# A change to a kernel

A Trainium2 kernel in raw Bass. Each change is traced through the code before it is run; then its result is given, and at the end why.

## The inputs

The reference program's inputs, by name, type and shape:

~~~text
L0_attn_x: float32 [8, 512, 128]
L0_ffn_gate_weight: float32 [64, 128]
L0_ffn_e_bias: float32 [64]
L0_ffn_w1: float32 [64, 64, 128]
L0_ffn_w2: float32 [64, 128, 64]
L0_ffn_w3: float32 [64, 64, 128]
L0_ffn_shared_gate: float32 [128, 128]
L0_ffn_shared_up: float32 [128, 128]
L0_ffn_shared_down: float32 [128, 128]
~~~

## The kernel

This version passes the check below. Parts that the changes do not touch are left out, as marked.

~~~python
from contextlib import ExitStack
import concourse.bass as bass
from concourse import mybir
ALU = mybir.AluOpType
ACT = mybir.ActivationFunctionType
AX = mybir.AxisListType
F32 = mybir.dt.float32
BF16 = mybir.dt.bfloat16
I32 = mybir.dt.int32
U32 = mybir.dt.uint32
P = 128
BATCHES, TOKENS, DIM = 8, 512, 128
HEADS = 16
HD = DIM // HEADS
TILES = TOKENS // P
# ... lines 16 to 20 left out
EXPERTS, TOP, GROUPS, TOP_GROUPS = 64, 8, 8, 4
# ... lines 22 to 24 left out
FF = 64
SCALE = 2.5
NORM_EPS = 1e-5
ALL_TOKENS = BATCHES * TOKENS
REC = DIM + EXPERTS + 1
W_COL, TOK_COL = DIM, DIM + EXPERTS
SUMS = 4
ACC_ROWS = ALL_TOKENS + CAP
# ... lines 33 to 47 stand in the diff
PHASES = {"prologue": PREP_JOBS, "first": PREP_JOBS, "mid": list(SLOT_OF), "last": POST_JOBS, "epilogue": POST_JOBS}
RUNS = {"prologue": 1, "first": 1, "mid": BATCHES - 2, "last": 1, "epilogue": 1}
PREP_STEPS = ["high", "rest", "middle", "low", "square", "norms", "largest",
# ... lines 51 to 62 stand in the diff
    with ExitStack() as ctx:
        def sb(name, shape, dt=F32):
            return ctx.enter_context(nc.sbuf_tensor(name, shape, dt))
        def psum(name, shape, dt=F32):
            return ctx.enter_context(nc.psum_tensor(name, shape, dt))
        def sem(name):
            return ctx.enter_context(nc.semaphore(name))
        records = nc.dram_tensor("records", (SLOTS, REC), F32, kind="Internal").ap()
        sums = [nc.dram_tensor(f"sums{j}", (ACC_ROWS, DIM), F32, kind="Internal").ap() for j in range(SUMS)]
# ... lines 72 to 80 left out
        token = sb("token", [P, TILES])
# ... lines 82 to 88 left out
        w2n = sb("w2n", [P, EXPERTS, FF])
        X = sb("X", [P, BATCHES * TILES * DIM])
        V = sb("V", [P, TILES, HEADS, VCOLS])
        centred = sb("centred", [P, 3, TILES * DIM])
# ... lines 93 to 96 left out
        slow_flag = sb("slow_flag", [P, BATCHES], I32)
        neg_small = sb("neg_small", [P, 1])
        shift = sb("shift", [P, BATCHES])
        AK = sb("AK", [P, TILES, HEADS, HEAD_ROWS], BF16)
        AQ = sb("AQ", [P, TILES, HEADS, HEAD_ROWS], BF16)
        LR = sb("LR", [P, HEADS // 2, 2, TOKENS], BF16)
        E = sb("E", [P, 2, QUAD, 2, TOKENS])
        OT = sb("OT", [P, TOKENS])
        rden = sb("rden", [P, TILES, QUAD])
        O = sb("O", [P, TILES, DIM])
# ... lines 107 to 111 left out
        rstd0 = sb("rstd0", [P, TILES])
# ... lines 113 to 115 left out
        x1 = sb("x1", [P, TILES, DIM])
        x1T = sb("x1T", [P, TOKENS])
        eg = sb("eg", [P, TOKENS])
        sg = sb("sg", [P, TOKENS])
        hT = sb("hT", [P, TOKENS])
        el = sb("el", [P, TILES * EXPERTS])
        scores = sb("scores", [P, TILES * EXPERTS])
        sfc = sb("sfc", [P, TILES * EXPERTS])
        hi4 = sb("hi4", [P, 32, 4])
        lo4 = sb("lo4", [P, 32, 4])
        hi2 = sb("hi2", [P, 32, 2])
        t2 = sb("t2", [P, 32, 2])
        u2 = sb("u2", [P, 32, 2])
        lo2 = sb("lo2", [P, 32, 2])
        hi1 = sb("hi1", [P, 32])
        t1 = sb("t1", [P, 32])
        u1 = sb("u1", [P, 32])
# ... lines 133 to 141 left out
        mask = sb("mask", [P, TILES * EXPERTS])
        mask_b = sb("mask_b", [P, TILES, EXPERTS], BF16)
        wsel = sb("wsel", [P, TILES * EXPERTS])
        wsum = sb("wsum", [P, TILES])
        count = sb("count", [P, EXPERTS])
        pos = sb("pos", [P, TILES * EXPERTS])
# ... lines 148 to 151 left out
        rec = sb("rec", [P, TILES, REC])
# ... lines 153 to 157 left out
        eh = X[:, 4 * GROUP_OF * REC:4 * GROUP_OF * REC + 2 * GROUP_OF * FF].rearrange(
            "p (s i f) -> p s i f", s=2, i=GROUP_OF)
        xeT = free_f32[:, 0:2 * GROUP_OF * CAP].rearrange("p (s c) -> p s c", s=2)
        h = free_f32[:, 8 * CAP:8 * CAP + 8 * FF].rearrange("p (s f) -> p s f", s=2)
        ehT = free_f32[:, 8 * CAP + 8 * FF:12 * CAP + 8 * FF].rearrange("p (s c) -> p s c", s=2)
        ye = centred[:, 0:2, :].rearrange("p s (i d) -> p s i d", i=GROUP_OF)
        weight = sb("weight", [P, 4, GROUP_OF])
        number = sb("number", [P, 4, GROUP_OF])
        target = sb("target", [P, 2, GROUP_OF], U32)
        last_y = [O, x1]
# ... lines 168 to 174 left out
        S = psum("S", [P, 4, 512])
        PV = [psum(f"PV{o}", [P, 512]) for o in range(2)]
        M = [psum(f"M{o}", [P, 512]) for o in range(2)]
        Mb = [m[:, :].bitcast(BF16) for m in M]
# ... lines 179 to 183 left out
        small_ready = sem("small_ready")
# ... lines 185 to 187 left out
        written = [sem(f"written{o}") for o in range(2)]
        read = [sem(f"read{o}") for o in range(2)]
# ... lines 190 to 200 left out
        row_scored = sem("row_scored")
        row_read = sem("row_read")
        row_parts = sem("row_parts")
        post = sem("post")
# ... lines 205 to 210 stand in the diff
        x_turned = sem("x_turned")
        x_copied = sem("x_copied")
# ... lines 213 to 218 stand in the diff
        weighted = sem("weighted")
        taken = sem("taken")
        added = [sem(f"added{j}") for j in range(SUMS)]
        parts_loaded = [sem(f"parts_loaded{j}") for j in range(2)]
# ... lines 223 to 228 left out
        def wait(eng, s, value):
            if isinstance(value, int):
                if value > 0:
                    eng.wait_ge(s, value)
            else:
                eng.wait_ge(s, value)
                eng.sem_inc(carrier, 1)
        def jobs_before(phase, b, bank):
            n = 0
            for name, jobs in PHASES.items():
                here = sum(BANK[j] == bank for j in jobs)
# ... lines 240 to 242 left out
        def job(phase, b, name):
            bank = BANK[name]
            here = [j for j in PHASES[phase] if BANK[j] == bank]
            return bank, jobs_before(phase, b, bank) + here.index(name)
        epilogue_end = [jobs_before("epilogue", 0, o) + sum(BANK[j] == o for j in POST_JOBS) for o in range(2)]
        def prep_at(q, step):
            return q * len(PREP_STEPS) + PREP_STEPS.index(step) + 1
        def post_at(p, step):
            return p * len(POST_STEPS) + POST_STEPS.index(step) + 1
        def act_post_at(p, step):
            return p * len(ACT_POST_STEPS) + ACT_POST_STEPS.index(step) + 1
# ... lines 254 to 257 left out
        def tokens_of(t, q, i=0, n=TILES):
            return t[:, bass.ds(q * TILES * DIM + i * DIM, n * DIM)]
        def iterations(eng, body):
            body("first", 0)
            with eng.Fori(1, BATCHES - 1) as b:
# ... lines 263 to 266 left out
        def _(sp):
# ... lines 268 to 280 left out
            sp.wait_ge(small_ready, 3)
# ... lines 282 to 287 left out
            sp.dma_start(w13[0:FF, :, :], w1.rearrange("e f h -> f e h")).then_inc(weights_loaded, 16)
            sp.dma_start(w13[FF:P, :, :], w3.rearrange("e f h -> f e h")).then_inc(weights_loaded, 16)
            sp.dma_start(w2n[:, :, :], w2.rearrange("e h f -> h e f")).then_inc(weights_loaded, 16)
            sp.wait_ge(scattered, 16 * BATCHES * TILES * TOP)
# ... lines 292 to 305 left out
            for j in range(SUMS):
                sp.wait_ge(added[j], 16 * STEPS)
# ... lines 308 to 320 left out
            with sp.Fori(0, BATCHES // 2 - 1) as r:
# ... lines 322 to 324 left out
            for u in range(2):
                store(BATCHES - 2 + u, u)
            for u in range(2):
                sp.wait_ge(stored[u], 16 * BATCHES // 2)
        @block.gpsimd
        def _(pool):
            def fill(t, value):
                nc.gpsimd.memset(t, value).then_inc(setup, 1)
            fill(mean_w[:, :], 1.0 / TOKENS)
# ... lines 334 to 344 left out
            fill(blank[:, 0:TOK_COL], 0.0)
# ... lines 346 to 356 left out
            nc.gpsimd.memset(AK[:, :, :, ROWS:ROWS + PARTS], 1.0).then_inc(constants, 1)
            def reduce_all(q):
                wait(pool, prep, prep_at(q, "largest"))
# ... lines 360 to 365 stand in the diff
                        pool.indirect_dma_start(
                            records, bass.IndirectOffsetOnAxis(ap=index[:, i * TOP + k:i * TOP + k + 1], axis=0),
                            rec[:, i, :], None, bounds_check=SLOTS - 1, oob_is_err=False).then_inc(scattered, 16)
                wait(pool, scattered, 16 * TILES * TOP * (p + 1))
                pool.sem_inc(record_free, 1)
            def batch(phase, b):
                if phase != "last":
                    reduce_all(b + 1)
                if phase != "first":
# ... lines 375 to 380 stand in the diff
            pool.wait_ge(dram_blank, 16 * SUMS)
            def add_rows(s, u):
                wait(pool, weighted, s + 1)
                for j in range(SUMS):
                    if not isinstance(s, int) or s >= 1:
                        wait(pool, added[j], 16 * s)
                    pool.indirect_dma_start(
                        sums[j], bass.IndirectOffsetOnAxis(ap=target[:, u, j:j + 1], axis=0),
                        ye[:, u, j, :], None, bounds_check=ACC_ROWS - 1, oob_is_err=True,
                        compute_op=ALU.add).then_inc(added[j], 16)
            for s in range(2):
                add_rows(s, s)
            with pool.Fori(1, STEPS // 2) as r:
# ... lines 394 to 396 left out
        def _(pe):
            def begin(phase, b, name):
                bank, n = job(phase, b, name)
                wait(pe, read[bank], n)
                return bank
            def mean(phase, b, q):
                wait(pe, x_loaded, 16 * (q + 1))
                m = begin(phase, b, "mean")
                for i in range(TILES):
                    mm = pe.matmul(M[m][:, 0:DIM], mean_w[:, :], tokens_of(X, q, i, 1), start=i == 0, stop=i == TILES - 1)
                mm.then_inc(written[m], 1)
            def turn(phase, b, q, j):
# ... lines 409 to 411 left out
                for side, A in enumerate((AK, AQ)):
                    for i in range(TILES):
                        mm = pe.transpose(Mb[m][:, side * TOKENS + i * P:side * TOKENS + (i + 1) * P],
                                          A[:, i, 2 * j:2 * j + 2, :].rearrange("p a c -> p (a c)"), ident_b[:, :])
                mm.then_inc(written[m], 1)
            def xt(phase, b, p):
                wait(pe, post, post_at(p, "x1_3"))
                m = begin(phase, b, "xt")
                for i in range(TILES):
                    mm = pe.transpose(M[m][:, i * P:(i + 1) * P], x1[:, i, :], ident[:, :])
                mm.then_inc(written[m], 1)
            def xt_copied(phase, b):
                bank, n = job(phase, b, "xt")
                wait(pe, read[bank], n + 1)
            def gate(phase, b, p):
                xt_copied(phase, b)
                m = begin(phase, b, "gate")
                pe.matmul(M[m][:, :], small_T[:, 1, :], x1T[:, :], start=True, stop=True).then_inc(written[m], 1)
            def logits(phase, b, p):
# ... lines 431 to 434 left out
                mm.then_inc(written[m], 1)
            def up(phase, b, p):
                m = begin(phase, b, "up")
                pe.matmul(M[m][:, :], small_T[:, 2, :], x1T[:, :], start=True, stop=True).then_inc(written[m], 1)
            def down(phase, b, p):
                bank, n = job(phase, b, "up")
                wait(pe, read[bank], n + 1)
# ... lines 442 to 445 left out
                mm.then_inc(written[m], 1)
            def positions(phase, b, p):
                wait(pe, post, post_at(p, "maskb"))
# ... lines 449 to 454 left out
                mm.then_inc(written[m], 1)
            def totals(phase, b, p):
# ... lines 457 to 459 left out
                mm.then_inc(written[m], 1)
# ... lines 461 to 497 left out
            def row_maxima(b):
# ... lines 499 to 519 left out
                with pe.Else():
                    pe.sem_inc(row_scored, 24)
            def batch(phase, b):
                for o in range(2):
                    wait(pe, read[o], jobs_before(phase, b, o))
                wait(pe, prep, prep_at(b, "shift"))
                row_maxima(b)
                for slot in range(SLOTS_PER_BATCH):
# ... lines 528 to 532 left out
                    if slot == 0 and phase != "first":
                        turn_quad(b - 1, QUADS - 1)
                    if slot in (6, 10, 14):
                        turn_quad(b, (slot - 6) // 4)
                    for name, at in SLOT_OF.items():
                        if at == slot and name in PHASES[phase]:
# ... lines 539 to 542 left out
            mean("prologue", 0, 0)
# ... lines 544 to 551 left out
            pe.wait_ge(small_ready, 5)
            iterations(pe, batch)
            turn_quad(BATCHES - 1, QUADS - 1)
            for name in POST_JOBS:
                run_job("epilogue", BATCHES, name)
            pe.wait_ge(weights_loaded, 16 * 3)
            for n in range(WEIGHT_JOBS):
                bank = n % 2
                pe.wait_ge(read[bank], epilogue_end[bank] + n // 2)
                for i in range(4):
# ... lines 562 to 566 left out
                    mm = pe.transpose(M[bank][:, i * P:(i + 1) * P], src, ident[:, :])
                mm.then_inc(written[bank], 1)
            def turn_x(s, u):
                if not isinstance(s, int) or s >= 2:
                    wait(pe, x_copied, s - 1)
                wait(pe, slots_loaded, 16 * (s + 1))
                for i in range(GROUP_OF):
                    mm = pe.transpose(S[:, u % 2, i * CAP:(i + 1) * CAP], slots_in[:, u % 4, i * REC:i * REC + DIM],
                                      ident[:, :])
# ... lines 576 to 582 stand in the diff
                                   w13_flat[:, bass.ds((GROUP_OF * s + i) * P, P)], start=True, stop=True)
                mm.then_inc(up_done, 1)
# ... lines 585 to 591 stand in the diff
            def down_step(s, u):
                wait(pe, h_copied, s + 1)
                for r in range(2):
                    mm = pe.matmul(M[u % 2][:, 2 * r * DIM:(2 * r + 2) * DIM], ehT[:, u % 2, r * CAP:(r + 1) * CAP],
                                   w2bd_flat[:, bass.ds((2 * s + r) * 2 * DIM, 2 * DIM)], start=True, stop=True)
# ... lines 597 to 599 left out
            for o in range(2):
                pe.wait_ge(read[o], epilogue_end[o] + WEIGHT_JOBS // 2)
            pe.wait_ge(pv_read, QUADS * BATCHES)
            pe.wait_ge(exp_done, CHUNKS * BATCHES)
            def step(s, u):
                whole = not isinstance(s, int)
                if whole or s < STEPS:
                    turn_x(s, u)
                if whole or 0 <= s - 1 < STEPS:
                    up_step(s - 1, u - 1)
                if whole or 0 <= s - 2 < STEPS:
                    turn_h(s - 2, u - 2)
                if whole or 0 <= s - 3 < STEPS:
                    if whole or s - 3 >= 2:
                        wait(pe, weighted, s - 4)
                    down_step(s - 3, u - 3)
            for s in range(8):
                step(s, s)
            with pe.Fori(2, STEPS // 4) as r:
                for u in range(4):
                    step(4 * r + u, u + 4)
            for s in range(STEPS, STEPS + 3):
                step(s, s)
        @block.scalar
        def _(act):
            def norm_start(p):
                wait(act, post, post_at(p, "moments3"))
# ... lines 627 to 632 stand in the diff
                nc.scalar.activation(eg[:, :], M[bank][:, :], ACT.Exp, scale=-1.0).then_inc(act_post, 1)
            def exp_logits(phase, b, p):
                bank, n = job(phase, b, "logits")
                wait(act, written[bank], n + 1)
                nc.scalar.activation(el[:, :], M[bank][:, 0:TILES * EXPERTS], ACT.Exp, scale=-1.0
                                     ).then_inc(read[bank], 1)
            def copy_quad(b, g):
# ... lines 640 to 642 left out
                nc.scalar.copy(OT[:, :], PV[g % 2][:, :]).then_inc(quad_copied, 1)
            def batch(phase, b):
                wait(act, prep, prep_at(b, "shift"))
                for slot in range(SLOTS_PER_BATCH):
                    u = slot // 2
                    for i in range(2 * (slot % 2), 2 * (slot % 2) + 2):
# ... lines 649 to 651 left out
                        wait(act, scored, b * CHUNKS + n + 1)
                        nc.scalar.activation(E[:, u % 2, i, :, :], S[:, 2 * (n % 2):2 * (n % 2) + 2, :], ACT.Exp,
                                             bias=shift[:, bass.ds(b, 1)]).then_inc(exp_done, 1)
                        if slot == 0 and i == 0 and phase != "first":
# ... lines 656 to 661 stand in the diff
                        nc.scalar.copy(V[:, :, :, 0:HD],
                                       tokens_of(X, b).rearrange("p (i h d) -> p i h d", i=TILES, h=HEADS)
                                       ).then_inc(v_built, 1)
# ... lines 665 to 682 stand in the diff
                    nc.scalar.copy(w13[:, 4 * n:4 * n + 4, :], M[1][:, :].rearrange("p (a c) -> p a c", a=4)
                                   ).then_inc(read[1], 1)
                else:
                    r = 4 * (n - EXPERTS // 4)
                    act.wait_ge(w2_cleared, 1)
                    src = M[1][:, :].rearrange("p (a c) -> p a c", a=4)
                    nc.scalar.copy(w2bd[0:FF, r:r + 4, 0:DIM], src[0:FF, :, :])
                    nc.scalar.copy(w2bd[FF:P, r:r + 4, DIM:2 * DIM], src[FF:P, :, :]).then_inc(read[1], 1)
            def copy_x(s, u):
                wait(act, x_turned, s + 1)
                if not isinstance(s, int) or s >= 2:
                    wait(act, up_done, s - 1)
                nc.scalar.copy(xeT[:, u % 2, :], S[:, u % 2, :]).then_inc(x_copied, 1)
# ... lines 696 to 710 stand in the diff
                for u in range(2):
                    step(2 * r + u, u + 2)
            step(STEPS, STEPS)
            def last_norm(q, u):
                wait(act, summed, sum_at(q, "moments3"))
                nc.scalar.activation(last_log[:, u, :], last_moments[:, u, :, 1], ACT.Ln, bias=eps[:, :]).then_inc(act_fin, 1)
                wait(act, act_fin, 2 * q + 1)
                nc.scalar.activation(last_rstd0[:, u, :], last_log[:, u, :], ACT.Exp, scale=-0.5).then_inc(act_fin, 1)
            with act.Fori(0, BATCHES // 2) as r:
# ... lines 720 to 722 left out
        def _(dve):
            v = nc.vector
            def refine(step, after, ready, moments, rstd0, rstd):
                step("veps", v.tensor_scalar(veps[:, :], moments[:, :, 1], NORM_EPS, None, ALU.add))
                ready()
                step("r2", v.tensor_tensor(r2[:, :], rstd0, rstd0, ALU.mult))
# ... lines 729 to 731 left out
                step("corr", v.tensor_scalar(r2[:, :], r2[:, :], -0.5, 1.5, ALU.mult, ALU.add))
                after("corr")
                step("rstd", v.tensor_tensor(rstd, r2[:, :], rstd0, ALU.mult))
# ... lines 735 to 741 left out
            def leave(b, g):
                src = PV[g % 2][:, :].rearrange("p (i h c) -> p i h c", i=TILES, h=QUAD)
                wait(dve, quad_turned, QUADS * b + g + 1)
                wait(dve, pv_read, QUADS * b + g)
                v.reciprocal(rden[:, :, :], src[:, :, :, HD]).then_inc(pv_recip, 1)
                wait(dve, pv_recip, QUADS * b + g + 1)
                dst = O[:, :, g * QUAD * HD:(g + 1) * QUAD * HD].rearrange("p i (h d) -> p i h d", h=QUAD)
                v.tensor_tensor(dst, src[:, :, :, 0:HD], rden[:, :, :].unsqueeze(3).to_broadcast([P, TILES, QUAD, HD]),
                                ALU.mult).then_inc(pv_read, 1)
            def row_maxima(b):
                flag = dve.value_load(slow_flag[0:1, bass.ds(b, 1)], min_val=0, max_val=1)
                with dve.If(flag > 0):
                    for hd in range(HEADS):
                        wait(dve, row_scored, b * 24 + hd + 1)
                        v.tensor_reduce(row_max[:, hd, :], S[:, :, :], AX.X, ALU.max, negate=True).then_inc(row_read, 1)
# ... lines 757 to 768 left out
                    for q in range(HEADS // 2):
                        wait(dve, row_scored, b * 24 + HEADS + q + 1)
                        v.tensor_copy(LR[:, q, 1, :], Sb[:, 0:TOKENS]).then_inc(row_read, 1)
                    v.memset(AQ[:, :, :, ROWS:ROWS + PARTS], 0.0).then_inc(row_parts, 1)
                with dve.Else():
                    dve.sem_inc(row_read, 24)
                    dve.sem_inc(row_parts, 6)
            def operand(A, lo, hi):
                return A[:, :, :, lo:hi].rearrange("p i h c -> p (i h) c")
            def prep_parts(phase, b, q, step, after):
                bank, n = job(phase, b, "mean")
                wait(dve, written[bank], n + 1)
                wait(dve, x_loaded, 16 * (q + 1))
                v.tensor_tensor(xc[:, :].rearrange("p (i d) -> p i d", i=TILES),
                                tokens_of(X, q).rearrange("p (i d) -> p i d", i=TILES),
                                M[bank][:, 0:DIM].unsqueeze(1).to_broadcast([P, TILES, DIM]),
                                ALU.subtract).then_inc(read[bank], 1)
                wait(dve, read[bank], n + 1)
# ... lines 787 to 795 left out
            def prep_rows(step, after):
                step("square", v.tensor_tensor(square[:, :], xc[:, :], xc[:, :], ALU.mult))
                after("square")
                step("norms", v.tensor_reduce(norms[:, :], square[:, :].rearrange("p (g d) -> p g d", d=HD), AX.X, ALU.add))
# ... lines 800 to 818 left out
            def take_turned(phase, b, j):
                bank, n = job(phase, b, f"lr{j}")
                wait(dve, written[bank], n + 1)
                v.tensor_copy(LR[:, j, :, :].rearrange("p a t -> p (a t)"), Mb[bank]).then_inc(read[bank], 1)
# ... lines 823 to 825 left out
                def step(self, name, ins):
                    assert self.names[self.order] == name, (self.names[self.order], name)
                    self.order += 1
                    ins.then_inc(self.s, 1)
                def after(self, name):
                    wait(dve, self.s, self.base + self.names.index(name) + 1)
            def post_norm(p, t):
                t.step("y", v.tensor_tensor(O[:, :, :].rearrange("p i d -> p (i d)"), O[:, :, :].rearrange("p i d -> p (i d)"),
                                            tokens_of(X, p), ALU.add))
                t.after("y")
                moments_of(t.step, t.after, O, stats, moments)
            def post_x1(p, t):
                t.after("moments3")
                refine(t.step, t.after, lambda: wait(dve, act_post, act_post_at(p, "rstd0")),
                       moments, rstd0[:, :], rstd[:, :])
# ... lines 841 to 868 stand in the diff
                                              ALU.add))
                t.after("sfc")
                s8 = sfc[:, :].rearrange("p (g e) -> p g e", e=PER_GROUP)
                t.step("hi4", v.tensor_tensor(hi4[:, :, :], s8[:, :, 0:4], s8[:, :, 4:8], ALU.max))
                t.step("lo4", v.tensor_tensor(lo4[:, :, :], s8[:, :, 0:4], s8[:, :, 4:8], ALU.min))
                t.after("lo4")
                t.step("hi2", v.tensor_tensor(hi2[:, :, :], hi4[:, :, 0:2], hi4[:, :, 2:4], ALU.max))
                t.step("t2", v.tensor_tensor(t2[:, :, :], hi4[:, :, 0:2], hi4[:, :, 2:4], ALU.min))
                t.step("u2", v.tensor_tensor(u2[:, :, :], lo4[:, :, 0:2], lo4[:, :, 2:4], ALU.max))
                t.after("u2")
                t.step("lo2", v.tensor_tensor(lo2[:, :, :], t2[:, :, :], u2[:, :, :], ALU.max))
                t.step("hi1", v.tensor_tensor(hi1[:, :], hi2[:, :, 0], hi2[:, :, 1], ALU.max))
                t.step("t1", v.tensor_tensor(t1[:, :], hi2[:, :, 0], hi2[:, :, 1], ALU.min))
                t.after("lo2")
                t.step("u1", v.tensor_tensor(u1[:, :], lo2[:, :, 0], lo2[:, :, 1], ALU.max))
                t.after("u1")
                t.step("lo1", v.tensor_tensor(lo1[:, :], t1[:, :], u1[:, :], ALU.max))
                t.after("lo1")
                t.step("gs", v.tensor_tensor(gs[:, :, :].rearrange("p i g -> p (i g)"), hi1[:, :], lo1[:, :], ALU.add))
# ... lines 888 to 899 left out
                t.step("rank", v.tensor_reduce(rank[:, :], gt[:, :, :, :].rearrange("p i a c -> p (i a) c"), AX.X, ALU.add))
                t.after("rank")
                t.step("keep", v.tensor_scalar(keep[:, :], rank[:, :], float(TOP_GROUPS), None, ALU.is_lt))
# ... lines 903 to 906 left out
                t.step("tmp0", v.tensor_scalar(tmp[:, :], tmp[:, :], 0.0, None, ALU.add))
# ... lines 908 to 914 left out
                t.step("mask", v.tensor_tensor(mask[:, :], left[:, :], tmp[:, :], ALU.not_equal))
                t.after("mask")
                t.step("maskb", v.tensor_copy(mask_b[:, :, :].rearrange("p i e -> p (i e)"), mask[:, :]))
            def post_shared_out(phase, b, p):
                bank, n = job(phase, b, "down")
                wait(dve, written[bank], n + 1)
                v.tensor_tensor(tokens_of(Z, p), M[bank][:, :], x1[:, :, :].rearrange("p i d -> p (i d)"), ALU.add
                                ).then_inc(read[bank], 1)
            def post_record(p, t):
                ie = lambda a: a[:, :].rearrange("p (i e) -> p i e", i=TILES)
                t.step("wsel", v.tensor_tensor(wsel[:, :], mask[:, :], scores[:, :], ALU.mult))
                t.after("wsel")
                t.step("wsum", v.tensor_reduce(wsum[:, :], ie(wsel), AX.X, ALU.add))
                t.after("wsum")
                t.step("wsum2", v.tensor_scalar(wsum[:, :], wsum[:, :], 1e-20, 1.0 / SCALE, ALU.add, ALU.mult))
                t.after("wsum2")
                t.step("wrec", v.reciprocal(wsum[:, :], wsum[:, :]))
                t.after("wrec")
# ... lines 933 to 942 stand in the diff
                wait(dve, written[bank], n + 1)
                v.tensor_tensor(ie(pos), M[bank][:, 0:TILES * EXPERTS].rearrange("p (i e) -> p i e", i=TILES),
                                count[:, :].unsqueeze(1).to_broadcast([P, TILES, EXPERTS]), ALU.add).then_inc(read[bank], 1)
                wait(dve, read[bank], n + 1)
                t.step("kept", v.scalar_tensor_tensor(kept[:, :], pos[:, :], float(CAP), mask[:, :], ALU.is_lt, ALU.mult))
                t.step("room", v.tensor_tensor(ie(key), slot_base[:, :].unsqueeze(1).to_broadcast([P, TILES, EXPERTS]),
                                               ie(pos), ALU.subtract))
                t.after("room")
                t.step("key", v.tensor_tensor(key[:, :], key[:, :], kept[:, :], ALU.mult))
                t.after("key")
                for i in range(TILES):
                    t.step(f"slots{i}", v.max(best[:, i, :], ie(key)[:, i, :]))
                t.after("slots3")
                t.step("index", v.tensor_scalar(index[:, :], best[:, :, :].rearrange("p i k -> p (i k)"), -1.0,
                                                float(SLOTS), ALU.mult, ALU.add))
            def post_totals(phase, b, p):
                bank, n = job(phase, b, "totals")
                wait(dve, written[bank], n + 1)
                v.tensor_tensor(count[:, :], M[bank][:, 0:EXPERTS], count[:, :], ALU.add).then_inc(read[bank], 1)
            def batch(phase, b):
                p, q = b - 1, b + 1
                t = Steps(post, POST_STEPS, p * len(POST_STEPS))
                w = Steps(prep, PREP_STEPS, q * len(PREP_STEPS))
                with_post, with_prep = phase != "first", phase != "last"
                row_maxima(b)
                if with_post:
                    leave(p, QUADS - 1)
                    wait(dve, pv_read, QUADS * b)
                    post_norm(p, t)
                if with_prep:
# ... lines 973 to 1007 stand in the diff
            v.memset(PV[0][:, :], 0.0).then_inc(banks_clear, 1)
            v.memset(PV[1][:, :], 0.0).then_inc(banks_clear, 1)
            dve.wait_ge(setup, SETUP)
            v.tensor_copy(slot_base[:, :], slot_base_i[:, :]).then_inc(small_ready, 1)
            v.tensor_copy(token[:, :], token_i[:, :]).then_inc(small_ready, 1)
            v.tensor_copy(blank[:, TOK_COL:REC], blank_i[:, :]).then_inc(small_ready, 1)
# ... lines 1014 to 1017 left out
            for j in range(8):
                take_turned("prologue", 0, j)
            prep_shift(0, w.step, w.after)
            dve.wait_ge(small_turned, 1)
            v.tensor_copy(small_T[:, 0, 0:EXPERTS], PV[1][:, 0:EXPERTS]).then_inc(small_ready, 1)
            v.tensor_copy(small_T[:, 1:4, :], PV[1][:, P:4 * P].rearrange("p (a c) -> p a c", a=3)).then_inc(small_ready, 1)
            dve.wait_ge(small_loaded, 16 * 5)
            dve.wait_ge(small_ready, 5)
            iterations(dve, batch)
            p = BATCHES - 1
            t = Steps(post, POST_STEPS, p * len(POST_STEPS))
            leave(p, QUADS - 1)
# ... lines 1030 to 1038 stand in the diff
            post_totals("epilogue", BATCHES, p)
            v.memset(w2bd, 0.0).then_inc(w2_cleared, 1)
            dve.wait_ge(w2_cleared, 1)
            for n in range(0, WEIGHT_JOBS, 2):
                dve.wait_ge(written[0], epilogue_end[0] + n // 2 + 1)
                src = M[0][:, :].rearrange("p (a c) -> p a c", a=4)
                if n < EXPERTS // 4:
                    v.tensor_copy(w13[:, 4 * n:4 * n + 4, :], src).then_inc(read[0], 1)
                else:
# ... lines 1048 to 1065 stand in the diff
                wait(dve, h_turned, s + 1)
                if not isinstance(s, int) or s >= 2:
                    wait(dve, down_done, s - 1)
                v.tensor_copy(ehT[:, u % 2, :], PV[u % 2][:, 0:2 * CAP]).then_inc(h_copied, 1)
            def take_weights(s, u):
# ... lines 1071 to 1073 left out
                v.tensor_copy(weight[:, u % 4, :], slots_flat[:, bass.ds((u % 4) * GROUP_OF * REC + W_COL + GROUP_OF * s,
                                                                        GROUP_OF, step=REC + 1)])
                v.tensor_copy(number[:, u % 4, :], slots_in[:, u % 4, TOK_COL::REC]).then_inc(taken, 1)
            def weigh_step(s, u):
# ... lines 1078 to 1083 left out
                for i in range(GROUP_OF):
                    last = v.tensor_scalar(ye[:, u % 2, i, :], M[u % 2][:, i * DIM:(i + 1) * DIM],
                                           weight[:, u % 4, i:i + 1], None, ALU.mult)
                last.then_inc(weighted, 1)
            def step(s, u):
                whole = not isinstance(s, int)
# ... lines 1090 to 1100 stand in the diff
                for u in range(4):
                    step(4 * r + u, u + 4)
            for s in range(STEPS, STEPS + 3):
                step(s, s)
            def last_sum(q, even, u):
# ... lines 1106 to 1110 left out
                t.step("a01", v.tensor_tensor(a[:, :], sums_in[:, SUMS * u, :], sums_in[:, SUMS * u + 1, :], ALU.add))
                t.step("a23", v.tensor_tensor(c[:, :], sums_in[:, SUMS * u + 2, :], sums_in[:, SUMS * u + 3, :], ALU.add))
                t.after("a23")
                t.step("sum", v.tensor_tensor(a[:, :], a[:, :], c[:, :], ALU.add))
# ... lines 1115 to 1117 left out
                t.step("y", v.tensor_tensor(y[:, :, :].rearrange("p i d -> p (i d)"), a[:, :], tokens_of(Z, q), ALU.add))
                t.after("y")
                moments_of(t.step, t.after, y, last_stats[:, u], last_moments[:, u])
            def last_out(q, even, u):
# ... lines 1122 to 1129 left out
                for i in range(TILES):
                    t.step(f"out{i}", v.tensor_scalar(normed[:, u, i * DIM:(i + 1) * DIM], last_y[u][:, i, :],
# ... lines 1132 to 1138 left out
            with dve.Fori(1, BATCHES // 2 - 1) as r:
# ... lines 1140 to 1143 left out
            last_sum(BATCHES - 1, BATCHES - 2, 1)
# ... lines 1145 to 1161 left out
~~~

## The check

Each version is built for the chip and then run in the instruction-level simulator with its race detector on. The run must end, and the outputs must be finite and agree with the reference within bounds. A version can fail by a data race, a semaphore race, a deadlock, NaN or inf, wrong values, a read of memory that it has not written, or a refusal by the build. The simulator fills memory that was never written with NaN and refuses most reads of bytes that still belong to an earlier tile.

## Change 1, to the kernel above

~~~diff
--- before.py
+++ after.py
@@ -33,15 +33,16 @@
 GROUP_OF = 4
 STEPS = EXPERTS // GROUP_OF
 BELOW_ALL = -1e30
+LARGEST_LOG = 1e19
 QUAD = 4
 QUADS = HEADS // QUAD
 UNITS = 2 * QUADS
 SLOTS_PER_BATCH = 2 * UNITS
 CHUNKS = 2 * HEADS
-BANK = {"mean": 0, "xt": 1, "gate": 0, "logits": 1, "up": 0, "down": 1, "pos": 1, "totals": 1,
-        "lr0": 0, "lr1": 0, "lr2": 0, "lr3": 1, "lr4": 0, "lr5": 1, "lr6": 0, "lr7": 1}
-SLOT_OF = {"mean": 0, "xt": 3, "gate": 4, "logits": 5, "up": 6, "down": 8, "lr0": 8, "pos": 9, "lr1": 9,
-           "totals": 10, "lr2": 10, "lr3": 11, "lr4": 12, "lr5": 13, "lr6": 15, "lr7": 15}
+BANK = {"mean": 0, "xt": 1, "gate": 0, "logits": 1, "up": 0, "lr0": 1, "lr1": 0, "down": 1, "lr2": 0, "lr3": 1,
+        "pos": 0, "lr4": 1, "totals": 0, "lr5": 0, "lr6": 1, "lr7": 0}
+SLOT_OF = {"mean": 0, "xt": 4, "gate": 5, "logits": 5, "up": 5, "lr0": 6, "lr1": 7, "down": 7, "lr2": 8, "lr3": 11,
+           "pos": 11, "lr4": 12, "totals": 12, "lr5": 13, "lr6": 15, "lr7": 15}
 PREP_JOBS = ["mean"] + [f"lr{j}" for j in range(8)]
 POST_JOBS = ["xt", "gate", "logits", "up", "down", "pos", "totals"]
 WEIGHT_JOBS = EXPERTS // 4 + EXPERTS // 8
@@ -51,12 +52,12 @@
               "r24", "r40", "l0", "l24", "l40", "slow", "neg_small", "shift"]
 POST_STEPS = (["y"] + [f"stats{i}" for i in range(4)] + [f"moments{i}" for i in range(4)]
               + ["veps", "r2", "vr2", "corr", "rstd"] + [f"x1_{i}" for i in range(4)]
-              + ["g1", "grec", "s1", "scores", "sfc", "hi4", "lo4", "hi2", "t2", "u2", "lo2", "hi1", "t1", "u1",
+              + ["g1", "s1", "scores", "sfc", "hi4", "lo4", "hi2", "t2", "u2", "lo2", "hi1", "t1", "u1",
                  "lo1", "gs", "ge", "gt", "geL", "beats", "rank", "keep", "tmp", "tmp0"]
               + [f"top{i}" for i in range(4)] + [f"rest{i}" for i in range(4)]
-              + ["mask", "maskb", "wsel", "wsum", "wsum2", "wrec", "recw", "recx", "rectok", "tokens",
+              + ["mask", "maskb", "wsel", "wsum", "wsum2", "wrec", "recw",
                  "kept", "room", "key"] + [f"slots{i}" for i in range(4)] + ["index"])
-ACT_POST_STEPS = ["log", "rstd0", "exp_gate"]
+ACT_POST_STEPS = ["log", "rstd0", "exp_gate", "gate_log", "gate_sigmoid"]
 SUM_STEPS = ["a01", "a23", "sum", "y"] + [f"stats{i}" for i in range(4)] + [f"moments{i}" for i in range(4)]
 OUT_STEPS = ["veps", "r2", "vr2", "corr", "rstd"] + [f"out{i}" for i in range(4)]
 def post_norm_block(nc, x, gate_w, e_bias, w1, w2, w3, s_gate, s_up, s_down, out):
@@ -205,6 +206,7 @@
         act_post = sem("act_post")
         scattered = sem("scattered")
         record_free = sem("record_free")
+        record = sem("record")
         w2_cleared = sem("w2_cleared")
         w2_ready = sem("w2_ready")
         slots_loaded = sem("slots_loaded")
@@ -213,6 +215,7 @@
         up_done = sem("up_done")
         exp_up = sem("exp_up")
         silu = sem("silu")
+        sigmoid = sem("sigmoid")
         h_turned = sem("h_turned")
         h_copied = sem("h_copied")
         down_done = sem("down_done")
@@ -360,6 +363,12 @@
                 nc.gpsimd.partition_all_reduce(largest_all[:, :], largest[:, :], P, bass.bass_isa.ReduceOp.max
                                                ).then_inc(all_reduced, 1)
             def scatter(p):
+                wait(pool, post, post_at(p, "x1_3"))
+                nc.gpsimd.tensor_copy(rec[:, :, 0:DIM], x1[:, :, :]).then_inc(record, 1)
+                nc.gpsimd.tensor_copy(rec[:, :, TOK_COL], token[:, :]).then_inc(record, 1)
+                wait(pool, record, 3 * p + 2)
+                nc.gpsimd.tensor_scalar(token[:, :], token[:, :], float(TOKENS), None, ALU.add).then_inc(record, 1)
+                wait(pool, record, 3 * p + 3)
                 wait(pool, post, post_at(p, "index"))
                 for i in range(TILES):
                     for k in range(TOP):
@@ -375,6 +384,7 @@
                     scatter(b - 1)
             reduce_all(0)
             pool.wait_ge(records_blank, 16)
+            pool.wait_ge(small_ready, 3)
             pool.sem_inc(record_free, 1)
             iterations(pool, batch)
             scatter(BATCHES - 1)
@@ -576,7 +586,7 @@
                 mm.then_inc(x_turned, 1)
             def up_step(s, u):
                 if not isinstance(s, int) or s >= 2:
-                    wait(pe, silu, 4 * s - 4)
+                    wait(pe, silu, 3 * s - 3)
                 wait(pe, x_copied, s + 1)
                 for i in range(GROUP_OF):
                     mm = pe.matmul(S[:, 2 + u % 2, i * P:(i + 1) * P], xeT[:, u % 2, i * CAP:(i + 1) * CAP],
@@ -585,7 +595,7 @@
             def turn_h(s, u):
                 if not isinstance(s, int) or s >= 2:
                     wait(pe, h_copied, s - 1)
-                wait(pe, silu, 4 * s + 4)
+                wait(pe, silu, 3 * s + 3)
                 for r in range(2):
                     mm = pe.transpose(PV[u % 2][:, r * P:(r + 1) * P], h[:, u % 2, r * P:(r + 1) * P], ident[:, :])
                 mm.then_inc(h_turned, 1)
@@ -627,6 +637,15 @@
                 nc.scalar.activation(log_v[:, :], moments[:, :, 1], ACT.Ln, bias=eps[:, :]).then_inc(act_post, 1)
                 wait(act, act_post, act_post_at(p, "log"))
                 nc.scalar.activation(rstd0[:, :], log_v[:, :], ACT.Exp, scale=-0.5).then_inc(act_post, 1)
+            def copy_x1T(phase, b):
+                bank, n = job(phase, b, "xt")
+                wait(act, written[bank], n + 1)
+                nc.scalar.copy(x1T[:, :], M[bank][:, :]).then_inc(read[bank], 1)
+            def gate_sigmoid(p):
+                wait(act, post, post_at(p, "g1"))
+                nc.scalar.activation(eg[:, :], sg[:, :], ACT.Ln).then_inc(act_post, 1)
+                wait(act, act_post, act_post_at(p, "gate_log"))
+                nc.scalar.activation(eg[:, :], eg[:, :], ACT.Exp, scale=-1.0).then_inc(act_post, 1)
             def exp_gate(phase, b, p):
                 bank, n = job(phase, b, "gate")
                 wait(act, written[bank], n + 1)
@@ -656,6 +675,12 @@
                             copy_quad(b - 1, QUADS - 1)
                         if slot in (6, 10, 14) and i == 0:
                             copy_quad(b, (slot - 6) // 4)
+                        if phase != "first" and i == 0:
+                            if slot == SLOT_OF["xt"] + 1:
+                                copy_x1T(phase, b)
+                            if slot == SLOT_OF["gate"] + 1:
+                                exp_gate(phase, b, b - 1)
+                                exp_logits(phase, b, b - 1)
                     if slot == 0:
                         wait(act, unit_weighed, b * UNITS)
                         wait(act, x_loaded, 16 * (b + 1))
@@ -665,18 +690,18 @@
                     if phase != "first":
                         if slot == 2:
                             norm_start(b - 1)
-                        if slot == SLOT_OF["gate"]:
-                            exp_gate(phase, b, b - 1)
-                        if slot == SLOT_OF["logits"]:
-                            exp_logits(phase, b, b - 1)
+                        if slot == SLOT_OF["gate"] + 1:
+                            gate_sigmoid(b - 1)
             nc.scalar.preload_act_table_set("natural_log_exp_and_others")
             act.wait_ge(setup, SETUP)
             act.wait_ge(banks_clear, 2)
             iterations(act, batch)
             copy_quad(BATCHES - 1, QUADS - 1)
             norm_start(BATCHES - 1)
+            copy_x1T("epilogue", BATCHES)
             exp_gate("epilogue", BATCHES, BATCHES - 1)
             exp_logits("epilogue", BATCHES, BATCHES - 1)
+            gate_sigmoid(BATCHES - 1)
             for n in range(1, WEIGHT_JOBS, 2):
                 act.wait_ge(written[1], epilogue_end[1] + n // 2 + 1)
                 if n < EXPERTS // 4:
@@ -696,15 +721,23 @@
             def exp_step(s, u):
                 wait(act, up_done, s + 1)
                 if not isinstance(s, int) or s >= 2:
-                    wait(act, silu, 4 * s - 4)
-                nc.scalar.activation(eh[:, u % 2, :, :], S[:, 2 + u % 2, :].rearrange(
-                    "p (i c) -> p i c", i=GROUP_OF)[:, :, 0:FF], ACT.Exp, scale=-1.0).then_inc(exp_up, 1)
+                    wait(act, silu, 3 * s - 3)
+                e = eh[:, u % 2, :, :]
+                nc.scalar.activation(e, S[:, 2 + u % 2, :].rearrange("p (i c) -> p i c", i=GROUP_OF)[:, :, 0:FF],
+                                     ACT.Exp, scale=-1.0).then_inc(exp_up, 1)
+            def sigmoid_step(s, u):
+                e = eh[:, u % 2, :, :]
+                wait(act, silu, 3 * s + 1)
+                nc.scalar.activation(e, e, ACT.Ln).then_inc(sigmoid, 1)
+                wait(act, sigmoid, 2 * s + 1)
+                nc.scalar.activation(e, e, ACT.Exp, scale=-1.0).then_inc(sigmoid, 1)
             def step(s, u):
                 whole = not isinstance(s, int)
                 if whole or s < STEPS:
                     copy_x(s, u)
                 if whole or 0 <= s - 1 < STEPS:
                     exp_step(s - 1, u - 1)
+                    sigmoid_step(s - 1, u - 1)
             step(0, 0)
             step(1, 1)
             with act.Fori(1, STEPS // 2) as r:
@@ -841,28 +874,24 @@
                 for i in range(TILES):
                     t.step(f"x1_{i}", v.tensor_scalar(x1[:, i, :], O[:, i, :], moments[:, i, 0:1], rstd[:, i:i + 1],
                                                       ALU.subtract, ALU.mult))
-            def post_x1T(phase, b):
-                bank, n = job(phase, b, "xt")
-                wait(dve, written[bank], n + 1)
-                v.tensor_copy(x1T[:, :], M[bank][:, :]).then_inc(read[bank], 1)
             def post_shared(phase, b, p, t):
                 wait(dve, act_post, act_post_at(p, "exp_gate"))
-                t.step("g1", v.tensor_scalar(sg[:, :], eg[:, :], 1.0, None, ALU.add))
-                t.after("g1")
-                t.step("grec", v.reciprocal(eg[:, :], sg[:, :]))
-                t.after("grec")
+                t.step("g1", v.tensor_scalar(sg[:, :], eg[:, :], LARGEST_LOG, 1.0, ALU.min, ALU.add))
+            def post_shared_h(phase, b, p, t):
+                wait(dve, act_post, act_post_at(p, "gate_sigmoid"))
                 bank, n = job(phase, b, "gate")
                 v.tensor_tensor(sg[:, :], M[bank][:, :], eg[:, :], ALU.mult).then_inc(read[bank], 1)
                 wait(dve, read[bank], n + 1)
                 bank, n = job(phase, b, "up")
                 wait(dve, written[bank], n + 1)
                 v.tensor_tensor(hT[:, :], M[bank][:, :], sg[:, :], ALU.mult).then_inc(read[bank], 1)
-            def post_route(phase, b, p, t):
+            def post_scores(phase, b, p, t):
                 bank, n = job(phase, b, "logits")
                 wait(dve, read[bank], n + 1)
                 t.step("s1", v.tensor_scalar(scores[:, :], el[:, :], 1.0, None, ALU.add))
                 t.after("s1")
                 t.step("scores", v.reciprocal(scores[:, :], scores[:, :]))
+            def post_route(p, t):
                 t.after("scores")
                 ie = lambda a: a[:, :].rearrange("p (i e) -> p i e", i=TILES)
                 t.step("sfc", v.tensor_tensor(ie(sfc), ie(scores), bias[:, :].unsqueeze(1).to_broadcast([P, TILES, EXPERTS]),
@@ -933,10 +962,6 @@
                 wait(dve, record_free, p + 1)
                 t.step("recw", v.tensor_tensor(rec[:, :, W_COL:W_COL + EXPERTS], ie(scores),
                                                wsum[:, :].unsqueeze(2).to_broadcast([P, TILES, EXPERTS]), ALU.mult))
-                t.step("recx", v.tensor_copy(rec[:, :, 0:DIM], x1[:, :, :]))
-                t.step("rectok", v.tensor_copy(rec[:, :, TOK_COL], token[:, :]))
-                t.after("rectok")
-                t.step("tokens", v.tensor_scalar(token[:, :], token[:, :], float(TOKENS), None, ALU.add))
             def post_pos(phase, b, p, t):
                 bank, n = job(phase, b, "pos")
                 ie = lambda a: a[:, :].rearrange("p (i e) -> p i e", i=TILES)
@@ -973,35 +998,37 @@
                     prep_parts(phase, b, q, w.step, w.after)
                 if with_post:
                     post_x1(p, t)
-                    post_x1T(phase, b)
                 if with_prep:
                     prep_rows(w.step, w.after)
                 if with_post:
                     post_shared(phase, b, p, t)
-                    post_route(phase, b, p, t)
-                    post_shared_out(phase, b, p)
+                    post_scores(phase, b, p, t)
+                    post_shared_h(phase, b, p, t)
+                if with_prep:
+                    take_turned(phase, b, 0)
+                    take_turned(phase, b, 1)
                 leave(b, 0)
                 if with_post:
+                    post_route(p, t)
+                    post_shared_out(phase, b, p)
+                if with_prep:
+                    take_turned(phase, b, 2)
+                    take_turned(phase, b, 3)
+                if with_post:
                     post_record(p, t)
+                    post_pos(phase, b, p, t)
+                leave(b, 1)
                 if with_prep:
-                    take_turned(phase, b, 0)
-                if with_post:
-                    post_pos(phase, b, p, t)
-                if with_prep:
-                    take_turned(phase, b, 1)
+                    take_turned(phase, b, 4)
                 if with_post:
                     post_totals(phase, b, p)
                 if with_prep:
-                    take_turned(phase, b, 2)
-                leave(b, 1)
-                if with_prep:
-                    for j in range(3, 6):
-                        take_turned(phase, b, j)
+                    take_turned(phase, b, 5)
                     prep_shift(q, w.step, w.after)
                 leave(b, 2)
                 if with_prep:
-                    for j in range(6, 8):
-                        take_turned(phase, b, j)
+                    take_turned(phase, b, 6)
+                    take_turned(phase, b, 7)
                     assert w.order == len(PREP_STEPS)
                 if with_post:
                     assert t.order == len(POST_STEPS)
@@ -1030,9 +1057,10 @@
             wait(dve, pv_read, QUADS * BATCHES)
             post_norm(p, t)
             post_x1(p, t)
-            post_x1T("epilogue", BATCHES)
             post_shared("epilogue", BATCHES, p, t)
-            post_route("epilogue", BATCHES, p, t)
+            post_scores("epilogue", BATCHES, p, t)
+            post_shared_h("epilogue", BATCHES, p, t)
+            post_route(p, t)
             post_shared_out("epilogue", BATCHES, p)
             post_record(p, t)
             post_pos("epilogue", BATCHES, p, t)
@@ -1048,18 +1076,18 @@
                     r = 4 * (n - EXPERTS // 4)
                     v.tensor_copy(w2bd[0:FF, r:r + 4, 0:DIM], src[0:FF, :, :])
                     v.tensor_copy(w2bd[FF:P, r:r + 4, DIM:2 * DIM], src[FF:P, :, :]).then_inc(read[0], 1)
+            def add_one(s, u):
+                e = eh[:, u % 2, :, :]
+                wait(dve, exp_up, s + 1)
+                v.tensor_scalar(e, e, LARGEST_LOG, 1.0, ALU.min, ALU.add).then_inc(silu, 1)
             def silu_step(s, u):
                 up_ = S[:, 2 + u % 2, :].rearrange("p (i c) -> p i c", i=GROUP_OF)
                 e = eh[:, u % 2, :, :]
-                wait(dve, exp_up, s + 1)
+                wait(dve, sigmoid, 2 * s + 2)
                 if not isinstance(s, int) or s >= 2:
                     wait(dve, h_turned, s - 1)
-                v.tensor_scalar(e, e, 1.0, None, ALU.add).then_inc(silu, 1)
-                wait(dve, silu, 4 * s + 1)
-                v.reciprocal(e, e).then_inc(silu, 1)
-                wait(dve, silu, 4 * s + 2)
                 v.tensor_tensor(e, up_[:, :, 0:FF], e, ALU.mult).then_inc(silu, 1)
-                wait(dve, silu, 4 * s + 3)
+                wait(dve, silu, 3 * s + 2)
                 v.tensor_tensor(h[:, u % 2, :].rearrange("p (i f) -> p i f", i=GROUP_OF), up_[:, :, FF:2 * FF], e,
                                 ALU.mult).then_inc(silu, 1)
             def copy_h(s, u):
@@ -1090,11 +1118,13 @@
                 if whole or s < STEPS:
                     take_weights(s, u)
                 if whole or 0 <= s - 1 < STEPS:
-                    silu_step(s - 1, u - 1)
+                    add_one(s - 1, u - 1)
                 if whole or 0 <= s - 2 < STEPS:
                     copy_h(s - 2, u - 2)
                 if whole or 0 <= s - 3 < STEPS:
                     weigh_step(s - 3, u - 3)
+                if whole or 0 <= s - 1 < STEPS:
+                    silu_step(s - 1, u - 1)
             for s in range(8):
                 step(s, s)
             with dve.Fori(2, STEPS // 4) as r:
~~~

### Trace

1. Inventory, in diff order.
- Constants: adds `LARGEST_LOG`; `BANK` and `SLOT_OF` are reordered (xt 4, gate/logits/up 5, lr0 6, lr1/down 7, and so on).
- `POST_STEPS` loses grec, recx, rectok, tokens; `ACT_POST_STEPS` grows from 3 to 5.
- New semaphores `record` and `sigmoid`.
- Pool `scatter`: copies `x1` and `token` into `rec` and advances `token`; Pool also waits on `small_ready` 3.
- PE: the `silu` thresholds go from 4 to 3 per step.
- ACT: new `copy_x1T` (M[1] to `x1T`, increments `read[1]`) and `gate_sigmoid` (Ln and Exp over `eg`); their calls go inside the chunk loop of `batch`, and into the epilogue.
- ACT expert part: `sigmoid_step` after `exp_step`.
- DVE: `post_x1T` removed, sigmoid reciprocals removed, `post_scores` and `post_shared_h` split out, the batch order rearranged, `add_one` split from `silu_step`.

2. Bank order. Mid jobs on bank 0 in `SLOT_OF` order are mean, gate, up, lr1, lr2, pos, totals, lr5, lr7: nine. Bank 1 has xt, logits, lr0, down, lr3, lr4, lr6: seven. DVE's new order reads bank 0 as mean (`prep_parts`), gate and up (`post_shared_h`), lr1, lr2, pos, totals, lr5, lr7. For bank 1, ACT is to read xt and logits, then DVE reads lr0, down, lr3, lr4, lr6. The sequences agree with `job`. For "first", bank 1 holds lr0, lr3, lr4, lr6, and DVE's order matches.

3. Could two engines' increments of `read[1]` mix? Each job on the bank starts with `wait(pe, read[bank], n)`, and each reader waits for `written[bank]` at n + 1. So job n+1 cannot be read before job n's increment. That chain holds only if every job has a reader that actually runs, which must be checked for each moved reader.

4. The moved reader of xt. `post_x1T` is gone from DVE, both in `batch` and in the epilogue. Its wait on `written` and its increment of `read` go with it. The replacement on ACT is `copy_x1T`, called in two places: `copy_x1T("epilogue", BATCHES)`, and in `batch` under

   `for i in range(2 * (slot % 2), 2 * (slot % 2) + 2):`
   `if phase != "first" and i == 0:`
   `if slot == SLOT_OF["xt"] + 1:`

   Does this guard ever hold? `SLOT_OF["xt"]` is 4, so the required slot is 5. At slot 5, `slot % 2` is 1 and the range is 2 to 4, so i takes 2 and 3. The value i == 0 does not occur at slot 5. At even slots i takes 0 and 1, but there slot is not 5. The two conditions are never true together, so no `copy_x1T` is emitted in "mid" or "last". These are Python conditions at trace time; nothing at run time can change that.

5. The neighbouring guard: `SLOT_OF["gate"] + 1` is 6, an even slot with i = 0 and 1, so `exp_gate` and `exp_logits` are emitted there. `copy_quad` at 0, 6, 10 and 14 also falls on even slots. Only the xt copy is lost.

6. Run with numbers. Bank 1 has 4 jobs in the prologue and 4 in "first". In batch b = 1 (mid), xt has n = 8. At slot 4 PE passes `wait(pe, read[bank], n)` once lr6 of batch 0 is read, transposes `x1`, and raises `written[1]` to 9. At slot 5 `gate` begins with `xt_copied`, which is `wait(pe, read[bank], n + 1)`: `read[1]` >= 9. The value is 8.

7. Can anything else raise `read[1]` to 9? The next reader is `exp_logits`, job 9, which waits for `written[1]` >= 10; PE issues logits only after gate. lr0 and down are later jobs with larger waits. The WEIGHT_JOBS reads and the epilogue `copy_x1T` come after ACT's whole `iterations`. So PE stays at the gate wait.

8. Do the other engines get past it? ACT reaches at most `exp_gate` at slot 6, which waits for the gate's `written[0]`, and PE has not issued that. DVE reaches `post_shared` and waits for `act_post` at "exp_gate". Pool's `scatter(0)` can copy `x1` and `token`, then waits for `post` at "index", which DVE cannot reach. All of them wait on PE, which waits on an increment that no instruction makes. This is a hang in the first mid trip, independent of the schedule. The bodies at 528-532 and 649-651 are left out, but they cannot supply an increment of job 8 without disturbing the job count that `jobs_before` gives.

9. Could an earlier failure come first? The prologue and batch 0 use only prep jobs. Pool's new `small_ready` wait of 3 is met by DVE's three copies before the prologue's `take_turned`. `x1T` is not read uninitialised, because the gate matmul sits behind the blocked wait.

10. Remaining places. The Pool read of `x1` in `scatter(p)` against DVE's next `x1_0` has no direct wait printed between them: `record_free` is waited for only before "recw". That pair first matters in batch 2, after the hang. `up` at slot 5 on the gate's bank needs `gate_sigmoid`, which ACT issues at the end of slot 6; whether PE has scored slot 6 by then depends on 528-532, which are left out. In the expert part `silu` now has three increments per step: add 3s+1, product 3s+2, h 3s+3. PE's 3s+3 and 3(s-2)+3 = 3s-3 agree with that, and `sigmoid` gives 2s+2 per step. The min with 1e19 keeps Ln's input finite.

11. Ranking. The missing xt copy is certain and is met first, in batch 1 at PE's gate; the possible `x1` race and the `up` placement come later or are undecided. The forecast is a deadlock: PE waits for `read[1]` to reach 9 while ACT, DVE and Pool wait behind it.

Verdict before the run: it deadlocks (chance of passing: 3 in 100).

### Result

The version deadlocked.

~~~text
DeadlockException: Deadlock detected!
simulate(): machine quiescent with 5 timeline(s) still parked — deadlock:
  Core 0: ACT waits for PE, PE waits for DVE, DVE waits for ACT.
  The program has branches, so an instruction said to be still to come may never run.
  Core 0: ACT is stuck at I-3312 (EventSemaphore, just before kernel.py:672): scored (Sem115) is 44 and must be >= 45. PE I-1489 (Matmult, kernel.py:486) adds 1 on each pass of its loop, and PE is stuck in that loop at I-1645; 63 more instructions would add to it.
  Core 0: PE is stuck at I-1645 (EventSemaphore, just before kernel.py:439): read1 (Sem112) is 8 and must be >= 9. DVE I-4291 (TensorCopy, kernel.py:855) would add 1, but comes 18 instructions after I-4259, where DVE is stuck; 22 more instructions would add to it.
  Core 0: DVE is stuck at I-4259 (EventSemaphore, just before kernel.py:879): act_post (Sem128) is 2 and must be >= 3. ACT I-3263 (Activation, kernel.py:637) adds 1 on each pass of its loop, and ACT is stuck in that loop at I-3312; 14 more instructions would add to it.
  Core 0: PL is stuck at I-339 (EventSemaphore, just before kernel.py:375): post (Sem127) is 18 and must be >= 64. DVE I-4125 (TensorTensor, kernel.py:866) adds 1 on each pass of its loop, and DVE is stuck in that loop at I-4259; 191 more instructions would add to it.
  Core 0: SP is stuck at I-83 (DMACopy, kernel.py:301): scattered (Sem129) is 0 and must be >= 4096. PL I-342 (DMACopy, kernel.py:375) would add 16, but comes 2 instructions after I-339, where PL is stuck; 95 more instructions would add to it.
~~~

## Trying a fix

Steps 4 to 8 hold: `read1` at 8, needing 9, is the uncopied xt; `i == 0` must be each slot's first chunk. Step 10's doubts need cures: 44 scored chunks put `up` before slot 6's, on which `gate_sigmoid` depends; `x1_0` needs a wait on Pool's `record`.

~~~diff
--- before.py
+++ after.py
@@ -42,5 +42,5 @@
 BANK = {"mean": 0, "xt": 1, "gate": 0, "logits": 1, "up": 0, "lr0": 1, "lr1": 0, "down": 1, "lr2": 0, "lr3": 1,
         "pos": 0, "lr4": 1, "totals": 0, "lr5": 0, "lr6": 1, "lr7": 0}
-SLOT_OF = {"mean": 0, "xt": 4, "gate": 5, "logits": 5, "up": 5, "lr0": 6, "lr1": 7, "down": 7, "lr2": 8, "lr3": 11,
+SLOT_OF = {"mean": 0, "xt": 4, "gate": 5, "logits": 5, "up": 6, "lr0": 6, "lr1": 7, "down": 7, "lr2": 8, "lr3": 11,
            "pos": 11, "lr4": 12, "totals": 12, "lr5": 13, "lr6": 15, "lr7": 15}
 PREP_JOBS = ["mean"] + [f"lr{j}" for j in range(8)]
@@ -676,5 +676,5 @@
                         if slot in (6, 10, 14) and i == 0:
                             copy_quad(b, (slot - 6) // 4)
-                        if phase != "first" and i == 0:
+                        if phase != "first" and i == 2 * (slot % 2):
                             if slot == SLOT_OF["xt"] + 1:
                                 copy_x1T(phase, b)
@@ -869,4 +869,5 @@
                 moments_of(t.step, t.after, O, stats, moments)
             def post_x1(p, t):
+                wait(dve, record, 3 * p)
                 t.after("moments3")
                 refine(t.step, t.after, lambda: wait(dve, act_post, act_post_at(p, "rstd0")),
~~~

At slot 5 ACT copies xt after chunk 10, so `read[1]` reaches 9. With `up` at slot 6, PE has likely scored chunks 12 and 13 before it waits for the gate's read, so ACT reaches `gate_sigmoid`. Waiting for `record` at 3p orders the old `x1` read before the new write, and Pool needs nothing later from DVE to get there. The risk left is a wait in the left-out PE or ACT lines, or a race hidden so far. Chance of passing: 82 in 100.

The patched version passed the check.

The run confirms the three edits together, in the simulator only; the patched version was not run on a chip. The guard hunk cures the hang shown. No run tested the `up` or the `record` hunk alone, so no run shows either to be necessary; placing `up` in slot 6 rests partly on left-out PE lines. Given up: `up` in slot 5. DVE's writes of `x1` now wait for Pool's copy of the previous batch, which they must not overlap.

## Why change 1 failed

The rule comes from the code: a wait is never met when every instruction that could still bring its count to the threshold stands behind that wait. Before the change `post_x1T` stood on DVE under no slot guard, and `up` in slot 6 came after an `exp_gate` in slot 4. The old "recx" read `x1` on DVE itself, before the next write. A chip would hang too; the Trainium skill's hang page lists unsatisfiable semaphore waits as a cause.

The trace in hindsight. The forecast of a deadlock was right, and step 4 decided it. Step 1 is false in one detail: the call of `gate_sigmoid` in `batch` stands after the chunk loop, at slot level, as step 10 has it. In the run ACT parked on `scored`, at slot 6's first chunk. Step 10 left `up` open on left-out lines; the scored count at the gate makes a second hang likely, since gate, logits and `up` shared slot 5. Its `x1` doubt was not run by itself; the patched version moves `up` and orders the `x1` pair, and it passed.

To carry over. When an instruction whose increment a wait counts is put under a Python guard, enumerate the values that the guard's variables take together and confirm that the call, with its semaphore increment, is emitted wherever the wait is. Then check that what the instruction follows on its engine does not need work that the waiting engine issues only after that wait.
